# Splitting the per-group output store into two half-group DMAs, with a new count on the `stored` semaphore

A Trainium2 kernel in raw Bass, reviewed for correctness before it was run.

## The reference

~~~python
import numpy as np
import jax
import jax.numpy as jnp
def _softmax(x, axis=-1):
    return jax.nn.softmax(x, axis=axis)
def _gelu(x):
    return jax.nn.gelu(x, approximate=True)
def _silu(x):
    return jax.nn.silu(x)
def _sigmoid(x):
    return jax.nn.sigmoid(x)
def _layernorm(x, axis=-1, eps=1e-05):
    m = jnp.mean(x, axis=axis, keepdims=True)
    v = jnp.var(x, axis=axis, keepdims=True)
    return (x - m) / jnp.sqrt(v + eps)
def _scatter_add(tgt, idx, src, axis=0):
    return tgt.at[idx].add(src)
def _segment_sum(src, seg, n):
    return jax.ops.segment_sum(src, seg, n)
kernel_name = 'mk_flamingo_gated_d1_seqx_r8_996d9e'
def setup_inputs(seed: int=0):
    np.random.seed(seed)
    _w = jnp.asarray
    def _rec_inputs():
        import jax
        import jax.numpy as jnp
        _rk = jax.random.key(seed)
        x = 7.22e-05 + 1 * jax.random.normal(jax.random.fold_in(_rk, 1), (64, 128, 128), jnp.float32)
        _lenS = 128 - jax.random.randint(jax.random.fold_in(_rk, 7), (64,), 0, max(1, 128 // 4) + 1, jnp.int32)
        _lenS2 = 120 - jax.random.randint(jax.random.fold_in(_rk, 8), (64,), 0, max(1, 120 // 4) + 1, jnp.int32)
        _ctx_768P = jax.random.normal(jax.random.fold_in(_rk, 11), (64, 16, 96), jnp.float32)
        _ctx_768c = jax.random.dirichlet(jax.random.fold_in(_rk, 511), 0.3 * jnp.ones((16,), jnp.float32), (64, 120))
        _ctx_768t = jnp.einsum('bsk,bkd->bsd', _ctx_768c, _ctx_768P)
        _ctx_768t = _ctx_768t * jax.lax.rsqrt(jnp.mean(jnp.square(_ctx_768t)) + 1e-12) * 0.953939
        ctx_768 = -0.000191848 + 0.999787 * (_ctx_768t + 0.3 * jax.random.normal(jax.random.fold_in(_rk, 611), (64, 120, 96), jnp.float32))
        _g = jax.random.normal(jax.random.fold_in(_rk, 9001), (2, 1), jnp.float32)
        _g = jnp.sign(_g) * jnp.maximum(jnp.abs(_g), 1.0) + (_g == 0) * 1.0
        g_xattn = _g[0]
        g_ffn = _g[1]
        return (x, ctx_768, g_xattn, g_ffn)
    x, ctx_768, g_xattn, g_ffn = _rec_inputs()
    def _L0_xattn_setup():
        import math
        import jax, jax.numpy as jnp
        import numpy as np
        B, SQ, SKV = (4, 256, 256)
        D_EMBED, D_CROSS, D_ATT, N_HEADS = (128, 96, 128, 16)
        D_HEAD = D_ATT // N_HEADS
        def _split_heads(t):
            b, s, _ = t.shape
            return t.reshape(b, s, N_HEADS, D_HEAD).transpose(0, 2, 1, 3)
        key = jax.random.key(seed)
        ks = jax.random.split(key, 10)
        s_e = 1.0 / math.sqrt(D_EMBED)
        s_c = 1.0 / math.sqrt(D_CROSS)
        s_a = 1.0 / math.sqrt(D_ATT)
        return {'x': jax.random.normal(ks[0], (B, SQ, D_EMBED), jnp.float32), 'y': jax.random.normal(ks[1], (B, SKV, D_CROSS), jnp.float32), 'Wq': jax.random.normal(ks[2], (D_EMBED, D_ATT), jnp.float32) * s_e, 'bq': jax.random.normal(ks[3], (D_ATT,), jnp.float32) * 0.01, 'Wk': jax.random.normal(ks[4], (D_CROSS, D_ATT), jnp.float32) * s_c, 'bk': jax.random.normal(ks[5], (D_ATT,), jnp.float32) * 0.01, 'Wv': jax.random.normal(ks[6], (D_CROSS, D_ATT), jnp.float32) * s_c, 'bv': jax.random.normal(ks[7], (D_ATT,), jnp.float32) * 0.01, 'Wo': jax.random.normal(ks[8], (D_ATT, D_EMBED), jnp.float32) * s_a, 'bo': jax.random.normal(ks[9], (D_EMBED,), jnp.float32) * 0.01}
    _L0_xattn_all = _L0_xattn_setup()
    _L0_xattn_in = {k: v for k, v in _L0_xattn_all.items() if k in ('Wq', 'bq', 'Wk', 'bk', 'Wv', 'bv', 'Wo', 'bo')}
    del _L0_xattn_all
    def _L0_ffn_setup():
        import jax, jax.numpy as jnp
        import numpy as np
        DIM = 128
        HEADS = 16
        HD = DIM // HEADS
        M = 32
        E = 4
        K = 2
        HID = 256
        MID = 256
        LB = 0.01
        EPS = 1.1920929e-07
        def _rms(x, w):
            return x * jax.lax.rsqrt(jnp.mean(x * x, axis=-1, keepdims=True) + EPS) * w
        def _gelu(x):
            return jax.nn.gelu(x, approximate=False)
        key = jax.random.key(seed)
        ks = jax.random.split(key, 20)
        d = DIM
        w = lambda k, s: jax.random.normal(k, s, jnp.float32) * 0.02
        return {'x': jax.random.normal(ks[0], (4, 128, d), jnp.float32), 'n1_w': jnp.ones((d,), jnp.float32), 'n2_w': jnp.ones((d,), jnp.float32), 'wq': w(ks[1], (d, d)), 'wk': w(ks[2], (d, d)), 'wv': w(ks[3], (d, d)), 'wo': w(ks[4], (d, d)), 'qn_w': jnp.ones((HD,), jnp.float32), 'kn_w': jnp.ones((HD,), jnp.float32), 'gate_w': w(ks[5], (E, d)), 'e0_up': w(ks[6], (HID, d)), 'e0_down': w(ks[7], (d, HID)), 'e1_w1': w(ks[8], (HID, d)), 'e1_w2': w(ks[9], (HID, d)), 'e1_down': w(ks[10], (d, HID)), 'e2_l1': w(ks[11], (MID, d)), 'e2_l2': w(ks[12], (HID, MID)), 'e2_l3': w(ks[13], (MID, HID)), 'e2_l4': w(ks[14], (d, MID)), 'e3_down': w(ks[15], (d, d)), 'e3_up': w(ks[16], (HID, d)), 'e3_out': w(ks[17], (d, HID))}
    _L0_ffn_all = _L0_ffn_setup()
    _L0_ffn_in = {k: v for k, v in _L0_ffn_all.items() if k in ('n1_w', 'n2_w', 'wq', 'wk', 'wv', 'wo', 'qn_w', 'kn_w', 'gate_w', 'e0_up', 'e0_down', 'e1_w1', 'e1_w2', 'e1_down', 'e2_l1', 'e2_l2', 'e2_l3', 'e2_l4', 'e3_down', 'e3_up', 'e3_out')}
    del _L0_ffn_all
    return {'x': x, 'ctx_768': ctx_768, 'g_xattn': g_xattn, 'g_ffn': g_ffn, 'L0_xattn_Wq': _L0_xattn_in['Wq'], 'L0_xattn_bq': _L0_xattn_in['bq'], 'L0_xattn_Wk': _L0_xattn_in['Wk'], 'L0_xattn_bk': _L0_xattn_in['bk'], 'L0_xattn_Wv': _L0_xattn_in['Wv'], 'L0_xattn_bv': _L0_xattn_in['bv'], 'L0_xattn_Wo': _L0_xattn_in['Wo'], 'L0_xattn_bo': _L0_xattn_in['bo'], 'L0_ffn_n1_w': _L0_ffn_in['n1_w'], 'L0_ffn_n2_w': _L0_ffn_in['n2_w'], 'L0_ffn_wq': _L0_ffn_in['wq'], 'L0_ffn_wk': _L0_ffn_in['wk'], 'L0_ffn_wv': _L0_ffn_in['wv'], 'L0_ffn_wo': _L0_ffn_in['wo'], 'L0_ffn_qn_w': _L0_ffn_in['qn_w'], 'L0_ffn_kn_w': _L0_ffn_in['kn_w'], 'L0_ffn_gate_w': _L0_ffn_in['gate_w'], 'L0_ffn_e0_up': _L0_ffn_in['e0_up'], 'L0_ffn_e0_down': _L0_ffn_in['e0_down'], 'L0_ffn_e1_w1': _L0_ffn_in['e1_w1'], 'L0_ffn_e1_w2': _L0_ffn_in['e1_w2'], 'L0_ffn_e1_down': _L0_ffn_in['e1_down'], 'L0_ffn_e2_l1': _L0_ffn_in['e2_l1'], 'L0_ffn_e2_l2': _L0_ffn_in['e2_l2'], 'L0_ffn_e2_l3': _L0_ffn_in['e2_l3'], 'L0_ffn_e2_l4': _L0_ffn_in['e2_l4'], 'L0_ffn_e3_down': _L0_ffn_in['e3_down'], 'L0_ffn_e3_up': _L0_ffn_in['e3_up'], 'L0_ffn_e3_out': _L0_ffn_in['e3_out']}
def reference(x, ctx_768, g_xattn, g_ffn, L0_xattn_Wq, L0_xattn_bq, L0_xattn_Wk, L0_xattn_bk, L0_xattn_Wv, L0_xattn_bv, L0_xattn_Wo, L0_xattn_bo, L0_ffn_n1_w, L0_ffn_n2_w, L0_ffn_wq, L0_ffn_wk, L0_ffn_wv, L0_ffn_wo, L0_ffn_qn_w, L0_ffn_kn_w, L0_ffn_gate_w, L0_ffn_e0_up, L0_ffn_e0_down, L0_ffn_e1_w1, L0_ffn_e1_w2, L0_ffn_e1_down, L0_ffn_e2_l1, L0_ffn_e2_l2, L0_ffn_e2_l3, L0_ffn_e2_l4, L0_ffn_e3_down, L0_ffn_e3_up, L0_ffn_e3_out):
    import jax
    import jax.numpy as jnp
    def _L0_xattn_ref(x, y, Wq, bq, Wk, bk, Wv, bv, Wo, bo):
        import math
        import jax, jax.numpy as jnp
        import numpy as np
        B, SQ, SKV = (4, 256, 256)
        D_EMBED, D_CROSS, D_ATT, N_HEADS = (128, 96, 128, 16)
        D_HEAD = D_ATT // N_HEADS
        def _split_heads(t):
            b, s, _ = t.shape
            return t.reshape(b, s, N_HEADS, D_HEAD).transpose(0, 2, 1, 3)
        q = _split_heads(x @ Wq + bq)
        k = _split_heads(y @ Wk + bk)
        v = _split_heads(y @ Wv + bv)
        scale = 1.0 / math.sqrt(D_HEAD)
        scores = jnp.einsum('bhqd,bhkd->bhqk', q, k) * scale
        weights = jax.nn.softmax(scores, axis=-1)
        out = jnp.einsum('bhqk,bhkd->bhqd', weights, v)
        out = out.transpose(0, 2, 1, 3).reshape(x.shape[0], x.shape[1], D_ATT)
        return out @ Wo + bo
    def _L0_ffn_ref(x, n1_w, n2_w, wq, wk, wv, wo, qn_w, kn_w, gate_w, e0_up, e0_down, e1_w1, e1_w2, e1_down, e2_l1, e2_l2, e2_l3, e2_l4, e3_down, e3_up, e3_out):
        import jax, jax.numpy as jnp
        import numpy as np
        DIM = 128
        HEADS = 16
        HD = DIM // HEADS
        M = 32
        E = 4
        K = 2
        HID = 256
        MID = 256
        LB = 0.01
        EPS = 1.1920929e-07
        def _rms(x, w):
            return x * jax.lax.rsqrt(jnp.mean(x * x, axis=-1, keepdims=True) + EPS) * w
        def _gelu(x):
            return jax.nn.gelu(x, approximate=False)
        B, T, C = x.shape
        h = _rms(x, n1_w)
        heads = lambda w_: (h @ w_.T).reshape(B, T, HEADS, HD).transpose(0, 2, 1, 3)
        q = _rms(heads(wq), qn_w)
        k = _rms(heads(wk), kn_w)
        v = heads(wv)
        scores = jnp.einsum('bhqd,bhkd->bhqk', q, k) * HD ** (-0.5)
        causal = jnp.tril(jnp.ones((T, T), bool))
        scores = jnp.where(causal[None, None], scores, -jnp.inf)
        attn = jax.nn.softmax(scores, axis=-1)
        ao = jnp.einsum('bhqk,bhkd->bhqd', attn, v).transpose(0, 2, 1, 3).reshape(B, T, C) @ wo.T
        ao = ao.at[:, :, :M].set(0.0)
        x = x + ao
        xf = _rms(x, n2_w).reshape(-1, C)
        N = xf.shape[0]
        logits = jnp.nan_to_num(xf @ gate_w.T)
        probs = jax.nn.softmax(logits, axis=-1)
        topv, topi = jax.lax.top_k(probs, K)
        topv = topv / (topv.sum(-1, keepdims=True) + 1e-08)
        wts = jnp.zeros((N, E), x.dtype).at[jnp.arange(N)[:, None], topi].add(topv)
        o0 = _gelu(xf @ e0_up.T) @ e0_down.T
        o1 = jax.nn.silu(xf @ e1_w1.T) * (xf @ e1_w2.T) @ e1_down.T
        o2 = _gelu(_gelu(_gelu(xf @ e2_l1.T) @ e2_l2.T) @ e2_l3.T) @ e2_l4.T
        o3 = _gelu(_gelu(xf @ e3_down.T) @ e3_up.T) @ e3_out.T
        moe = wts[:, 0:1] * o0 + wts[:, 1:2] * o1 + wts[:, 2:3] * o2 + wts[:, 3:4] * o3
        moe = moe.reshape(B, T, C).at[:, :, :M].set(0.0)
        return x + moe
    x = x + jnp.tanh(g_xattn[0]) * _L0_xattn_ref(_layernorm(x, axis=-1), ctx_768, L0_xattn_Wq, L0_xattn_bq, L0_xattn_Wk, L0_xattn_bk, L0_xattn_Wv, L0_xattn_bv, L0_xattn_Wo, L0_xattn_bo)
    x = x + jnp.tanh(g_ffn[0]) * _L0_ffn_ref(_layernorm(x, axis=-1), L0_ffn_n1_w, L0_ffn_n2_w, L0_ffn_wq, L0_ffn_wk, L0_ffn_wv, L0_ffn_wo, L0_ffn_qn_w, L0_ffn_kn_w, L0_ffn_gate_w, L0_ffn_e0_up, L0_ffn_e0_down, L0_ffn_e1_w1, L0_ffn_e1_w2, L0_ffn_e1_down, L0_ffn_e2_l1, L0_ffn_e2_l2, L0_ffn_e2_l3, L0_ffn_e2_l4, L0_ffn_e3_down, L0_ffn_e3_up, L0_ffn_e3_out)
    return x
_drawn_inputs = setup_inputs
def setup_inputs(seed=0):
    import zlib
    import numpy as np
    out = dict(_drawn_inputs(seed))
    spreads = {'L0_ffn_n1_w': (1.0, 0.2),
     'L0_ffn_n2_w': (1.0, 0.6),
     'L0_ffn_qn_w': (1.0, 0.6),
     'L0_ffn_kn_w': (1.0, 0.6)}
    factors = {'L0_xattn_bq': 8.0,
     'L0_xattn_bk': 64.0,
     'L0_xattn_bv': 6.3,
     'L0_xattn_bo': 6.232,
     'L0_ffn_e1_w1': 4.113,
     'L0_ffn_e1_w2': 4.036,
     'L0_ffn_e1_down': 4.044,
     'L0_ffn_e2_l1': 8.0,
     'L0_ffn_e2_l2': 8.0,
     'L0_ffn_e2_l3': 8.0,
     'L0_ffn_e2_l4': 8.0,
     'L0_ffn_e3_down': 8.0,
     'L0_ffn_e3_up': 8.0,
     'L0_ffn_e3_out': 8.0,
     'L0_ffn_e0_up': 8.0,
     'L0_ffn_e0_down': 8.0}
    for name, (base, spread) in spreads.items():
        noise = np.random.default_rng([zlib.crc32(name.encode()), seed]).standard_normal(out[name].shape)
        drawn = base * np.exp(spread * noise) if base else spread * noise
        out[name] = jnp.asarray(drawn.astype(out[name].dtype))
    for name, factor in factors.items():
        out[name] = (out[name] * factor).astype(out[name].dtype)
    return out
~~~

## The kernel before

This version passed the check below.

Parts that the change does not touch are left out, as marked.

~~~python
from contextlib import ExitStack
import numpy as np
import concourse.bass as bass
from concourse import mybir
F32 = mybir.dt.float32
BF16 = mybir.dt.bfloat16
F32R = mybir.dt.float32r
ALU = mybir.AluOpType
ACT = mybir.ActivationFunctionType
AX = mybir.AxisListType
P = 128
SEQS = 64
KV = 120
DC = 96
H = 16
HD = 8
E = 4
HID = 256
KEEP = 32
UP = P - KEEP
G = 4
NG = SEQS // G
TOK = G * P
CT = G * KV
HT = 4
NT = H // HT
VW = HD + 1
PACK = 2
VS = PACK * VW
PAIRS = G // 2
SLOTS = 8
SPLIT = 3
HIGH_LOW = {"q": (0, 1, 0), "k": (0, 0, 1)}
LN_EPS = 1e-5
RMS_EPS = 1.1920929e-07
SCALE = float(HD) ** -0.5
MASKED = -1e30
BLOCK = 8
STEEP, SLIGHT = 2.0 ** 17, 8.0
F32_MAX = float(np.finfo(np.float32).max)
WCOLS = [("Wq", P), ("Wk", P), ("Wv", P), ("Wo", P), ("wqk", 2 * P), ("wv", P), ("wo", UP), ("gate", P),
         ("e0_up", HID), ("e1_w1", HID), ("e1_w2", HID), ("e2_l1", HID), ("e2_l2", 2 * HID), ("e2_l3", 2 * HID),
         ("e3_down", P), ("e3_up", HID),
         ("down0", 2 * UP), ("down1", 2 * UP), ("down2", 2 * UP), ("down3", 2 * UP)]
VCOLS = ["bv", "bq", "bk", "n1", "n2", "qn", "kn", "gx", "gf"]
ROWS = ["bo"]
HID_AT = {"e1": 0, "e2_l1": 2, "e0_up": 4, "e3_down": 6, "e2_l2": 0, "e2_l3": 2, "e3_up": 4}
DOWN_OF = {0: "e0_up", 1: "e1", 2: "e2_l3", 3: "e3_up"}
DOWNS = [1, 0, 2, 3]
OP = {"N": "A", "A": "A", "B": "B", "D": "B"}
RINGS = {"w": ["w0", "w1", "w2", "w3"], "s2": ["s2a", "s2b"], "f": ["s2a", "s2b"], "pv": ["pv"], "t": ["t"]}
BANKS = ["w0", "w1", "w2", "w3", "s2a", "s2b", "pv", "t"]
def exact(part, b, first):
    return [(part, "s2", (b, c), "s2") for c in range(first, first + 2)]
def estimate(part, b):
    return [(part, "s1", (b, c), "w") for c in range(NT)]
def values(part, b):
    return [(part, "pv", (b, c), "pv" if b % 2 and c == NT - 1 else None) for c in range(NT)]
def one(part, work, index=0, ring="w"):
    return [(part, work, index, ring)]
def fill(part, name, c, ring="f"):
    return [(part, "fill", (name, c), ring)]
def down(e, half):
    return [("M", "down", (e, half), "w")]
def self_attention():
    return (one("N", "load", 0, None)
            + exact("D", 0, 0) + down(1, 0) + one("B", "qk", 0) + one("B", "qk", 1) + exact("D", 0, 2)
            + down(1, 1) + one("B", "qk", 2) + one("B", "qk", 3)
            + exact("D", 1, 0) + down(0, 0) + estimate("A", 0) + exact("D", 1, 2)
            + one("B", "squares", 0, None) + values("D", 0)
            + exact("D", 2, 0) + down(0, 1) + estimate("A", 1) + exact("D", 2, 2)
            + values("D", 1) + one("B", "sums", 0, None)
            + exact("D", 3, 0) + one("D", "oT", 0, "t") + estimate("A", 2) + exact("D", 3, 2)
            + values("D", 2) + one("D", "nT", 0, "t") + one("B", "root", 0, None))
def second_experts():
    return (fill("M", "e2_l2", 0) + one("D", "wo", 0, "t") + one("B", "scale", 0, None) + fill("M", "e2_l2", 1)
            + values("D", 3) + estimate("A", 3) + fill("M", "e3_up", 0) + one("D", "oT", 1, "t") + fill("M", "e3_up", 1)
            + one("N", "stats", 0, None)
            + one("D", "nT", 1, "t") + one("A", "mT") + fill("M", "e2_l3", 0) + one("D", "wo", 1, "t")
            + one("D", "out", 0, None) + one("D", "squares", 0, None) + one("N", "norm", 0, None) + one("B", "qT") + one("B", "kT")
            + fill("M", "e2_l3", 1, "w"))
def cross_attention():
    return (exact("A", 0, 0) + one("B", "v") + exact("A", 0, 2) + down(2, 0) + one("N", "xT")
            + exact("A", 1, 0) + down(2, 1) + estimate("B", 0) + exact("A", 1, 2)
            + one("D", "norm", 0, None) + one("B", "init", 0, None) + one("B", "copy", 0, None) + values("A", 0)
            + exact("A", 2, 0) + down(3, 0) + estimate("B", 1) + exact("A", 2, 2)
            + values("A", 1) + down(3, 1) + one("M", "store", 0, None) + one("D", "xfT")
            + exact("A", 3, 0) + one("A", "oT", 0, "t") + estimate("B", 2) + exact("A", 3, 2)
            + values("A", 2) + one("D", "logits") + one("A", "nT", 0, "t"))
def first_experts():
    return (fill("D", "e1_w1", 0, "w") + one("A", "wo", 0, "t") + fill("D", "e1_w2", 0, "w") + values("A", 3)
            + one("D", "gates", 0, None) + fill("D", "e1_w1", 1, "w") + one("A", "oT", 1, "t") + fill("D", "e1_w2", 1, "w")
            + one("A", "nT", 1, "t") + fill("D", "e2_l1", 0) + one("A", "wo", 1, "t") + one("A", "stats", 0, None)
            + one("N", "base", 0, None) + estimate("B", 3) + fill("D", "e2_l1", 1) + fill("D", "e3_down", 0) + one("N", "q")
            + one("D", "gates", 1, None) + one("A", "norm", 0, None) + one("B", "mT") + one("N", "v") + one("N", "k")
            + fill("D", "e0_up", 0) + one("A", "hT") + one("D", "gates", 2, None) + fill("D", "e0_up", 1, "w")
            + one("D", "gates", 3, None) + one("D", "gates", 4, None))
def slot_of(part, b, c):
    return (("AD".index(part) * G + b) * NT + c) % SLOTS
SCHEDULE = self_attention() + second_experts() + cross_attention() + first_experts()
def bank_of_each_use():
    at, out = dict.fromkeys(RINGS, 0), {}
    for part, work, index, ring in SCHEDULE:
        if ring:
            out[part, work, index] = RINGS[ring][at[ring] % len(RINGS[ring])]
            at[ring] += 1
    return out
BANK = bank_of_each_use()
def uses_before(parts, key=None):
    n = dict.fromkeys(BANKS, 0)
    for part, work, index, ring in SCHEDULE:
        if (part, work, index) == key:
            break
        if ring and part in parts:
            n[BANK[part, work, index]] += 1
    return n
PARTS = "NABDM"
RAMP = [(-1, "N"), (0, "NA"), (1, "NAB"), (2, "NABD")]
LOOP = (3, NG - 1)
TAIL = [(NG - 1, "ABDM"), (NG, "BDM"), (NG + 1, "DM"), (NG + 2, "M")]
class Step:
    def __init__(self, t, parts):
        self.t, self.parts = t, parts
        self.works = [(p, w, i) for p, w, i, _ in SCHEDULE if p in parts]
        self.before = {k: uses_before(parts, k)[BANK[k]] for k in self.works if k in BANK}
        full = uses_before(PARTS)
        self.base = dict.fromkeys(BANKS, 0)
        for t0, p in RAMP + TAIL:
            if parts == PARTS or t0 >= t:
                continue
            for b, n in uses_before(p).items():
                self.base[b] += n
# ... lines 133 to 140 left out
    def first(self, part):
        return self.parts != PARTS and self.group(part) == 0
    def fills(self, *key):
        return self.base[BANK[key]] + self.before[key] + 1
    def drains(self, sources, fill=None):
        uses = {}
        for key in sources:
            uses[BANK[key]] = max(uses.get(BANK[key], 0), self.before[key] + 1)
        if fill is not None:
            uses[BANK[fill]] = max(uses.get(BANK[fill], 0), self.before[fill])
        pairs = [(bank, self.base[bank] + n) for bank, n in uses.items()]
        return [(bank, n) for bank, n in pairs if not isinstance(n, int) or n > 0]
# ... lines 153 to 167 left out
def build(nc, x, ctxT, weights, vcols, rows, out):
    ctx = ExitStack()
    with ctx:
        def sb(name, shape, dt=F32):
            return ctx.enter_context(nc.sbuf_tensor(name, shape, dt))
        def sem(name):
            return ctx.enter_context(nc.semaphore(name))
        psum = {b: ctx.enter_context(nc.psum_tensor(f"ps_{b}", [P, 512], F32)) for b in BANKS}
        filled = {b: sem(f"filled_{b}") for b in BANKS}
        drained = {b: sem(f"drained_{b}") for b in BANKS}
        W = sb("W", [P, sum(n for _, n in WCOLS)])
# ... lines 179 to 191 left out
        rms_eps = sb("rms_eps", [P, G])
        one = sb("one", [P, 1])
        tick = sb("tick", [P, 1])
        lower = sb("lower", [P, E * E])
        above = sb("above", [P, 1, P], BF16)
        causal = {o: sb("causal_" + o, [P, P], BF16) for o in "qk"}
        of_head, pick = sb("of_head", [P, NT, HT]), sb("pick", [P, HT])
        xt, xb, xn, x1, xc, x2, yb, ym, hb = (sb(n, [P, G, P]) for n in ("xt", "xb", "xn", "x1", "xc", "x2", "yb", "ym", "hb"))
        ctT = sb("ctT", [DC, CT])
        xnT, xfT = (sb(n, [P, TOK]) for n in ("xnT", "xfT"))
        hT = sb("hT", [P, TOK])
        keys = {"A": KV, "B": P}
        xf = sb("xf", [P, G, P])
        split = {o: sb("split_" + o, [P, 2, TOK], F32R) for o in "qk"}
        scratch = {p + o: nc.dram_tensor(f"scratch_{p}{o}", [P * SPLIT, TOK], F32, kind="Internal").ap() for p in "AB" for o in "qk"}
# ... lines 207 to 211 left out
        VB = {p: sb("V" + p, [P, G * H * VS + VW]) for p in "AB"}
        V = {p: VB[p][:, VW:VW + G * H * VS].rearrange("p (n e) -> p n e", e=VS) for p in "AB"}
# ... lines 214 to 223 left out
        sq = sb("sq", [P, G, 2 * P])
        sqM = xf
        probs = sb("probs", [P, SLOTS, TOK])
        th, tu = hid[:, 5], hid[:, 4]
        stA, stB = sb("stA", [P, G, 6]), sb("stB", [P, G, 6])
        mvA, mvB = sb("mvA", [P, G, 2]), sb("mvB", [P, G, 2])
        veA, veB = sb("veA", [P, G]), sb("veB", [P, G])
        rsA = sb("rsA", [P, G])
        rB = sb("rB", [P, 6, G])
        hs, hr = sb("hs", [P, 2 * H * G]), sb("hr", [P, 2 * H * G])
        ssM, msM, rM = sb("ssM", [P, G]), sb("msM", [P, G]), sb("rM", [P, G])
        lg = sb("lg", [P, 8, G, E])
        sm = sb("sm", [P, 5, G])
        cmp = sb("cmp", [P, 2, G, E, E])
        gates = sb("gates", [P, G, E])
        const_loaded, weights_loaded = sem("const_loaded"), sem("weights_loaded")
        a_cleared, b_cleared = sem("a_cleared"), sem("b_cleared")
        setup_pe, bias_ready = sem("setup_pe"), sem("bias_ready")
        setup_dve, setup_pool, setup_act = sem("setup_dve"), sem("setup_pool"), sem("setup_act")
        setup_pool_chain = sem("setup_pool_chain")
        x_loaded, ctx_loaded, stored = sem("x_loaded"), sem("ctx_loaded"), sem("stored")
        kd_ready = {p: sem("kd_ready" + p) for p in "AB"}
        stacks_loaded = {p: sem("stacks_loaded" + p) for p in "AB"}
        m_loaded = {p: sem("m_loaded" + p) for p in "AB"}
        cast_ready = {p: sem("cast_ready" + p) for p in "AB"}
        high_ready = {o: sem("high_ready_" + o) for o in "qk"}
        split_stored = {o: sem("split_stored_" + o) for o in "qk"}
        a_stats, a_rstd, xn_ready, x1_base = (sem(n) for n in ("a_stats", "a_rstd", "xn_ready", "x1_base"))
        x1_copied, b_stats, b_pow, b_rs, hb_ready = (sem(n) for n in ("x1_copied", "b_stats", "b_pow", "b_rs", "hb_ready"))
        x2_ready, sq_ready, hs_ready, root_ready, hr_ready, qk_ready = (sem(n) for n in ("x2_ready", "sq_ready", "hs_ready", "root_ready", "hr_ready", "qk_ready"))
        y_ready = sem("y_ready")
        m_sq, m_ms, m_r, xf_ready, kept = (sem(n) for n in ("m_sq", "m_ms", "m_r", "xf_ready", "kept"))
        gate_step, gate_exp, silu_tanh = (sem(n) for n in ("gate_step", "gate_exp", "silu_tanh"))
        rden_ready = {p: sem("rden_ready" + p) for p in "AB"}
        masked = sem("masked")
        causal_ready, causal_chain = sem("causal_ready"), sem("causal_chain")
        GROUP_STACKS, GROUP_M, USE_STORED = 16 * 2 * HT, 16 * HT, 16 * SPLIT
        def uses_of_split(st, part):
            g = st.group(part)
            if part == "N":
                return 0 if st.first("N") else 2 * g - 1
            return min(2 * g + 2, 2 * NG - 1) if isinstance(g, int) else 2 * g + 2
        SETUP_DVE, SETUP_POOL, SETUP_ACT = 1, 1, 1
        GATE_STEPS = 16
        CONSTANTS = 32
        block = ctx.enter_context(nc.Block())
        @block.sync
        def _(sp):
            sp.dma_start(vc[:], vcols).then_inc(const_loaded, 16)
            sp.dma_start(bo, rows).then_inc(const_loaded, 16)
            def store_split(st, part, to, o):
                key = (part, {"N": o, "B": o + "T"}[part], 0)
                sp.wait_ge(drained[BANK[key]], st.fills(*key))
                width = G * keys[to] if o == "k" else TOK
                rows3 = scratch[to + o].rearrange("(p s) t -> p s t", s=SPLIT)
                for s in range(SPLIT):
                    sp.dma_start(rows3[:, s, 0:width], split[o][:, HIGH_LOW[o][s], 0:width].bitcast(F32)).then_inc(split_stored[o], 16)
            def load_stacks(st, part, to):
                n = uses_of_split(st, part)
                sp.wait_ge(split_stored["q"], n * USE_STORED + USE_STORED)
                sp.wait_ge(split_stored["k"], n * USE_STORED + USE_STORED)
                rows = HD * SPLIT
                for j in range(HT):
                    at = slice(32 * j, 32 * j + rows)
                    q, k = (scratch[to + o].rearrange("(c j r) t -> j r c t", j=HT, r=rows)[j] for o in "qk")
                    sp.dma_start(qd[to][at, j, :, :].bitcast(F32), q).then_inc(stacks_loaded[to], 16)
                    sp.dma_start(kst[to][at, :, :].bitcast(F32), k[:, :, 0:G * keys[to]]).then_inc(stacks_loaded[to], 16)
            def step(st):
                for part, work, index in st.works:
                    g = st.group(part)
                    if (part, work) == ("N", "load"):
                        if not st.first("N"):
                            sp.wait_ge(xn_ready, g)
                            sp.wait_ge(x1_base, g)
                            sp.wait_ge(kd_ready["A"], g)
                        sp.dma_start(xt[:], x[bass.ds(g * G, G), :, :].rearrange("b t d -> t b d")).then_inc(x_loaded, 16)
                        sp.dma_start(ctT[:], ctxT[:, bass.ds(g * CT, CT)]).then_inc(ctx_loaded, 16)
                    elif (part, work) == ("N", "k"):
                        if st.parts == "N":
                            sp.wait_ge(setup_dve, SETUP_DVE)
                        store_split(st, "N", "A", "q")
                        store_split(st, "N", "A", "k")
                        if st.parts == "N":
                            sp.wait_ge(a_cleared, 1)
                        else:
                            sp.wait_ge(filled[BANK["A", "s2", (G - 1, NT - 1)]], st.fills("A", "s2", (G - 1, NT - 1)))
                        load_stacks(st, "N", "A")
                    elif (part, work) == ("B", "kT"):
                        store_split(st, "B", "B", "q")
                        store_split(st, "B", "B", "k")
                        if st.first("B"):
                            sp.wait_ge(b_cleared, 1)
                        else:
                            sp.wait_ge(filled[BANK["D", "s2", (G - 1, NT - 1)]], st.fills("D", "s2", (G - 1, NT - 1)))
                        load_stacks(st, "B", "B")
                    elif (part, work) == ("M", "store"):
                        for bank, n in st.drains([("M", "down", (DOWNS[-1], half)) for half in range(PAIRS)]):
                            sp.wait_ge(drained[bank], n)
                        sp.dma_start(out[bass.ds(g * G, G), :, :].rearrange("b t d -> t b d"), ym[:]).then_inc(stored, 16)
                    elif work == "mT":
                        sp.wait_ge(drained[BANK[part, "mT", 0]], st.fills(part, "mT", 0))
                        for j in range(HT):
                            row = 32 * j + HD * SPLIT
                            sp.dma_start(qd[part][row:row + 1, j, :, :].rearrange("p c (b q) -> p (c b) q", b=G).bitcast(F32),
                                         mTr[part][j * NT * G:(j + 1) * NT * G, :].bitcast(F32)).then_inc(m_loaded[part], 16)
            run_steps(sp, step)
            sp.wait_ge(stored, NG * 16)
        @block.gpsimd
        def _(pool):
            chain = [0]
            def link(ins):
                chain[0] += 1
                ins.then_inc(setup_pool_chain, 1)
                pool.wait_ge(setup_pool_chain, chain[0])
            link(pool.memset(identf[:], 0.0))
            link(pool.affine_select(out=identf[:], in_=identf[:], compare_op=ALU.not_equal, fill=1.0, base=0,
                                    pattern=[[-1, P]], channel_multiplier=1))
            link(pool.tensor_copy(identb[:], identf[:]))
            link(pool.memset(above[:], 0.0))
            link(pool.affine_select(out=above[:], in_=above[:], compare_op=ALU.is_ge, fill=MASKED, base=0,
                                    pattern=[[0, 1], [-1, P]], channel_multiplier=1))
            link(pool.memset(neg_half[:], -0.5))
            link(pool.memset(rms_eps[:], RMS_EPS))
            link(pool.memset(one[:], 1.0))
            link(pool.memset(lower[:], 0.0))
            for e in range(E):
                if e:
                    link(pool.memset(lower[:, e * E:e * E + e], 1.0))
            link(pool.memset(of_head[:], 1.0))
            link(pool.affine_select(out=of_head[:], in_=of_head[:], compare_op=ALU.is_ge, fill=0.0, base=0,
                                    pattern=[[-32, NT], [-HD, HT]], channel_multiplier=1))
            link(pool.affine_select(out=of_head[:], in_=of_head[:], compare_op=ALU.is_ge, fill=0.0, base=HD - 1,
                                    pattern=[[32, NT], [HD, HT]], channel_multiplier=-1))
            link(pool.tensor_tensor(pick[:], of_head[:, 0], of_head[:, 1], ALU.add))
            link(pool.tensor_tensor(pick[:], pick[:], of_head[:, 2], ALU.add))
            link(pool.tensor_tensor(pick[:], pick[:], of_head[:, 3], ALU.add))
            link(pool.memset(VB["A"][:], 0.0))
            link(pool.memset(VB["B"][:], 0.0))
            pool.memset(V["A"][:, :, HD:VW], 1.0)
            link(pool.memset(V["B"][:, :, HD:VW], 1.0))
            pool.memset(rB[:], 0.0).then_inc(setup_pool, 1)
            pool.wait_ge(setup_pool, 1)
            ones = one[:].rearrange("p (a b) -> p a b", a=1).to_broadcast([P, G, P])
            def causal_factors():
                made = [0]
                def then(ins):
                    made[0] += 1
                    ins.then_inc(causal_chain, 1)
                    pool.wait_ge(causal_chain, made[0])
                def keep(tile, base, by_row, by_group, by_column):
                    then(pool.affine_select(out=tile, in_=tile, compare_op=ALU.is_ge, fill=0.0, base=base,
                                            pattern=[[by_group, NT], [by_column, P]], channel_multiplier=by_row))
# ... lines 376 to 399 left out
            def step(st):
                for part, work, index in st.works:
# ... lines 402 to 433 left out
                    elif (part, work) == ("N", "base"):
# ... lines 435 to 437 left out
                        else:
                            last = ("A", "wo", PAIRS - 1)
                            pool.wait_ge(drained[BANK[last]], st.fills(*last))
                        pool.tensor_tensor(xb[:], xt[:], gxbo[:].rearrange("p (a d) -> p a d", a=1).to_broadcast([P, G, P]),
                                           ALU.add).then_inc(x1_base, 1)
                        if st.first("N"):
                            causal_factors()
                    elif (part, work) == ("D", "s2") and index[1] % 2:
                        b, c = index
                        slot = slot_of(part, b, c - 1)
                        tile = probs[:, slot:slot + 2, :].rearrange("p s (h q) -> p (s h) q", h=HT)
                        for bank, n in st.drains([("D", "s2", (b, c - 1)), ("D", "s2", index)]):
                            pool.wait_ge(drained[bank], n)
                        n = b * NT // 2 + c // 2
                        if n or not st.first("D"):
                            pool.wait_ge(masked, g * (G * NT // 2) + n)
                        pool.tensor_tensor(tick[:], one[:], one[:], ALU.mult)
                        pool.affine_select(out=tile, in_=tile, compare_op=ALU.is_ge, fill=0.0, base=0,
                                           pattern=[[0, 2 * HT], [1, P]], channel_multiplier=-1).then_inc(masked, 1)
# ... lines 457 to 462 left out
        def _(act):
# ... lines 464 to 467 left out
            def queries_or_keys(st, part, to, o, **affine):
                key = (part, {"N": o, "B": o + "T"}[part], 0)
                width = G * keys[to] if o == "k" else TOK
                bank = psum[BANK[key]][:, 0:width]
                act.wait_ge(filled[BANK[key]], st.fills(*key))
                nc.scalar.activation((qTb if o == "q" else kTb)[to][:], bank, ACT.Identity, **affine).then_inc(cast_ready[to], 1)
                n = uses_of_split(st, part)
# ... lines 475 to 477 left out
            def step(st):
                for part, work, index in st.works:
# ... lines 480 to 482 left out
                    if (part, work) == ("N", "xT"):
                        act.wait_ge(full, st.fills(*key))
                        nc.scalar.activation(xnT[:], bank[:], ACT.Copy).then_inc(done, 1)
                    elif (part, work) == ("N", "q"):
# ... lines 487 to 494 left out
                    elif (part, work) == ("D", "xfT"):
                        act.wait_ge(full, st.fills(*key))
                        nc.scalar.activation(xfT[:], bank[:], ACT.Identity, scale=col["n2"]).then_inc(done, 1)
                    elif (part, work) == ("N", "v"):
                        act.wait_ge(full, st.fills(*key))
                        nc.scalar.activation(V["A"][0:KV, :, 0:HD],
                                             bank[0:KV, :].rearrange("p (n d) -> p n d", d=HD), ACT.Copy).then_inc(done, 1)
                    elif (part, work) == ("A", "hT"):
                        act.wait_ge(full, st.fills(*key))
                        nc.scalar.activation(hT[:], bank[:], ACT.Identity, scale=col["n1"]).then_inc(done, 1)
                    elif (part, work) == ("B", "qk"):
                        act.wait_ge(full, st.fills(*key))
                        nc.scalar.activation(qk[:, index, :], bank[:, 0:2 * P], ACT.Copy).then_inc(done, 1)
                    elif (part, work) == ("B", "v"):
                        act.wait_ge(full, st.fills(*key))
                        nc.scalar.activation(V["B"][:, :, 0:HD],
                                             bank[:].rearrange("p (n d) -> p n d", d=HD), ACT.Copy).then_inc(done, 1)
# ... lines 512 to 521 left out
                    elif work == "mT":
                        act.wait_ge(full, st.fills(*key))
                        nc.scalar.activation(mTr[OP[part]][:], bank[0:G * H, 0:P], ACT.Copy).then_inc(done, 1)
                    elif work == "fill" and index[0] == "e1_w1":
                        if index[1]:
                            for b, n in st.drains([("D", "fill", ("e1_w1", index[1] - 1))]):
                                act.wait_ge(drained[b], n)
                        act.wait_ge(full, st.fills(*key))
                        nc.scalar.activation(th, bank[:], ACT.Tanh, scale=0.5).then_inc(silu_tanh, 1)
                    elif work == "fill" and index[0] in HID_AT:
                        if index == ("e0_up", 0):
                            for b, n in st.drains([("D", "fill", ("e1_w1", 1)), ("D", "fill", ("e1_w2", 1))]):
                                act.wait_ge(drained[b], n)
                        act.wait_ge(full, st.fills(*key))
                        nc.scalar.activation(hid[:, HID_AT[index[0]] + index[1], :], bank[:], ACT.Gelu).then_inc(done, 1)
                    elif work == "s2":
                        k = keys[OP[part]]
                        act.wait_ge(full, st.fills(*key))
                        nc.scalar.activation(probs[0:k, slot_of(part, *index), :], bank[0:k, :], ACT.Exp,
                                             scale=SCALE if part == "A" else 1.0).then_inc(done, 1)
                    elif work == "pv" and key in BANK:
                        act.wait_ge(full, st.fills(*key))
                        nc.scalar.activation(oT[:], bank[:], ACT.Copy).then_inc(done, 1)
                    elif work == "nT":
                        act.wait_ge(full, st.fills(*key))
                        nc.scalar.activation(onT[:], bank[:, 0:2 * P], ACT.Copy).then_inc(done, 1)
            run_steps(act, step)
        @block.vector
        def _(dve):
            def statistics(src, stats_of, mv, ve, stats, g):
# ... lines 552 to 559 left out
                dve.wait_ge(stats, g * 3 + 2)
                nc.vector.tensor_scalar(ve[:], mv[:, :, 1], LN_EPS, None, ALU.add).then_inc(stats, 1)
            def low_part(st, part, to, o, affine, scalar):
                key = (part, {"N": o, "B": o + "T"}[part], 0)
                width = G * keys[to] if o == "k" else TOK
                dve.wait_ge(high_ready[o], uses_of_split(st, part) + 1)
                nc.vector.scalar_tensor_tensor(out=split[o][:, 1, 0:width], in0=psum[BANK[key]][:, 0:width], scalar=scalar,
                                               in1=split[o][:, 0, 0:width].bitcast(F32), op0=affine, op1=ALU.subtract)\
                    .then_inc(drained[BANK[key]], 1)
            def block_diagonal_keys(part, to, g):
                dve.wait_ge(cast_ready[to], g * 2 + 2)
# ... lines 571 to 573 left out
            def step(st):
                for part, work, index in st.works:
# ... lines 576 to 581 left out
                    elif (part, work) == ("N", "norm"):
# ... lines 583 to 587 left out
                        if st.parts == "N":
# ... lines 589 to 591 left out
                            dve.wait_ge(bias_ready, 1)
                            nc.vector.tensor_scalar(gxbo[:], gxbo[:], gx, None, ALU.mult).then_inc(bias_ready, 1)
                    elif (part, work) == ("A", "stats"):
                        for b, n in st.drains([("A", "wo", u) for u in range(PAIRS)]):
# ... lines 596 to 637 left out
                    elif (part, work) == ("D", "logits"):
                        logits = bank[:].rearrange("p (b e) -> p b e", b=G)[:, :, 0:E]
                        dve.wait_ge(full, st.fills(*key))
                        nc.vector.tensor_scalar(lg[:, 0], logits, 0.0, F32_MAX, ALU.max, ALU.min)
                        nc.vector.tensor_scalar(lg[:, 1], logits, 0.0, -F32_MAX, ALU.min, ALU.max).then_inc(done, 1)
                    elif (part, work) == ("D", "gates"):
                        choose_experts(st, g, index)
                    elif work == "s1":
                        b, c = index
                        k = keys[OP[part]]
                        dve.wait_ge(full, st.fills(*key))
                        nc.vector.tensor_reduce(mneg[OP[part]][:, :, c, b],
                                                bank[:, 0:HT * k].rearrange("p (h k) -> p h k", h=HT),
                                                AX.X, ALU.max, negate=True).then_inc(done, 1)
                    elif work == "fill" and index[0] == "e1_w2":
# ... lines 653 to 658 left out
                        nc.vector.scalar_tensor_tensor(out=tu, in0=th, scalar=1.0, in1=psum[u][:],
                                                       op0=ALU.add, op1=ALU.mult).then_inc(drained[u], 1)
                        dve.wait_ge(drained[u], st.fills("D", "fill", ("e1_w1", c)))
                        dve.wait_ge(full, st.fills(*key))
                        nc.vector.scalar_tensor_tensor(out=hid[:, HID_AT["e1"] + c, :], in0=tu, scalar=0.5, in1=bank[:],
                                                       op0=ALU.mult, op1=ALU.mult).then_inc(done, 1)
                    elif work == "down":
# ... lines 666 to 668 left out
                        if index == (DOWNS[0], 0):
                            if not st.first("M"):
                                dve.wait_ge(stored, g * 16)
                            dve.wait_ge(y_ready, g + 1)
                            nc.vector.tensor_copy(ym[:, :, 0:KEEP], yb[:, :, 0:KEEP])
                        elif n:
                            for b, v in st.drains([("M", "down", (DOWNS[n - 1], half))]):
                                dve.wait_ge(drained[b], v)
                        dve.wait_ge(full, st.fills(*key))
                        for i in range(2):
                            b = 2 * half + i
# ... lines 680 to 683 left out
                    elif work == "oT":
                        dve.wait_ge(full, st.fills(*key))
                        v = bank[:].rearrange("p (n w) -> p n w", w=32)[:, :, 0:VS].rearrange("p n (i e) -> p n i e", e=VW)
                        r = rden[:].rearrange("p (n i a) -> p n i a", i=PACK, a=1)
                        nc.vector.reciprocal(r, v[:, :, :, HD:VW]).then_inc(rden_ready[OP[part]], 1)
                        dve.wait_ge(rden_ready[OP[part]], g * PAIRS + index + 1)
                        nc.vector.tensor_tensor(on[:].rearrange("p (n i d) -> p n i d", i=PACK, d=HD), v[:, :, :, 0:HD],
                                                r.to_broadcast([P, 2 * H // PACK, PACK, HD]), ALU.mult).then_inc(done, 1)
                    elif work == "wo" and part == "A":
                        if index == 0:
                            dve.wait_ge(x1_base, g + 1)
                            if not st.first("A"):
                                dve.wait_ge(x1_copied, g)
                        dve.wait_ge(full, st.fills(*key))
                        two = slice(2 * index, 2 * index + 2)
                        nc.vector.scalar_tensor_tensor(out=x1[:, two, :], in0=bank[:, 0:2 * P].rearrange("p (s d) -> p s d", s=2),
                                                       scalar=gx, in1=xb[:, two, :], op0=ALU.mult, op1=ALU.add).then_inc(done, 1)
                    elif work == "wo":
                        dve.wait_ge(full, st.fills(*key))
                        two = slice(2 * index, 2 * index + 2)
                        nc.vector.tensor_tensor(x2[:, two, KEEP:P], bank[:, 0:2 * UP].rearrange("p (s d) -> p s d", s=2),
# ... lines 705 to 711 left out
            def choose_experts(st, g, piece):
# ... lines 713 to 719 left out
                if piece == 0:
                    spot = BANK["D", "logits", 0]
                    dve.wait_ge(drained[spot], st.fills("D", "logits", 0))
                    link(nc.vector.tensor_tensor(lg[:, 4], lg[:, 0], lg[:, 1], ALU.add))
                    link(nc.vector.tensor_reduce(sm[:, 0], lg[:, 4], AX.X, ALU.max, negate=True))
# ... lines 725 to 758 left out
            dve.wait_ge(setup_act, SETUP_ACT)
            nc.vector.tensor_scalar(qns[:], col["qn"], SCALE, None, ALU.mult).then_inc(setup_dve, 1)
            dve.wait_ge(setup_dve, 1)
            dve.wait_ge(setup_pool, SETUP_POOL)
            run_steps(dve, step)
        @block.tensor
        def _(pe):
# ... lines 766 to 770 left out
            def transposes(st, key, of, n, sources=()):
                for b, v in st.drains(sources, key):
                    pe.wait_ge(drained[b], v)
                for b in range(n):
                    ins = nc.tensor.transpose(psum[BANK[key]][:, b * P:(b + 1) * P], of(b), identf[:])
                ins.then_inc(filled[BANK[key]], 1)
            def step(st):
                for part, work, index in st.works:
# ... lines 779 to 826 left out
                    elif work == "s1" and index[1] == NT - 1:
# ... lines 828 to 844 left out
                        for c in range(NT):
                            rows = slice(c * 32, c * 32 + 32)
                            mm(tile[c], qTb[p][rows, b * P:(b + 1) * P], kd[p][rows, :, b * k:(b + 1) * k],
                               start=p == "A", stop=True).then_inc(filled[BANK[tiles[c]]], 1)
                    elif work == "mT":
                        for b, v in st.drains([(part, "s1", (G - 1, NT - 1)), (part, "s1", (G - 1, NT - 2))], key):
# ... lines 851 to 923 left out
                    elif work == "fill":
                        name, c = index
                        for b, v in st.drains([("D", "xfT", 0)], key):
                            pe.wait_ge(drained[b], v)
                        mm(bank[:], w[name][:, c * P:(c + 1) * P], xfT[:], start=True, stop=True).then_inc(done, 1)
            run_steps(pe, step)
def kernel(**inputs):
# ... lines 931 to 951 left out
    cols = {"bv": packed(a["bv"]), "bq": a["bq"], "bk": a["bk"], "n1": f["n1_w"], "n2": f["n2_w"], "qn": _np.tile(f["qn_w"], H),
            "kn": _np.tile(f["kn_w"], H), "gx": _np.repeat(i["g_xattn"], P), "gf": _np.repeat(i["g_ffn"], P)}
# ... lines 954 to 961 left out
    args = [nc.dram_tensor(f"in_{n}", v.shape, mybir.dt.from_np(v.dtype), kind="ExternalInput").ap() for n, v in arrays.items()]
    o = nc.dram_tensor("out_x", (SEQS, P, P), F32, kind="ExternalOutput").ap()
# ... lines 964 to 967 left out
~~~

## The change

The result of each group of four sequences used to leave in one DMA, issued after both halves of the last expert's down projection had drained. This version issues one store per half, so the first two sequences go out as soon as `("M", "down", (3, 0))` is drained, while the second half is still being computed. Each store waits only for its own half, moves two sequences of `ym`, and adds 16 to `stored`. A constant `GROUP_STORED = 16 * PAIRS` gives the total per group, and the end of the kernel waits for `NG * GROUP_STORED`.

~~~diff
--- before.py
+++ after.py
@@ -82,10 +82,10 @@
 def cross_attention():
     return (exact("A", 0, 0) + one("B", "v") + exact("A", 0, 2) + down(2, 0) + one("N", "xT")
             + exact("A", 1, 0) + down(2, 1) + estimate("B", 0) + exact("A", 1, 2)
             + one("D", "norm", 0, None) + one("B", "init", 0, None) + one("B", "copy", 0, None) + values("A", 0)
-            + exact("A", 2, 0) + down(3, 0) + estimate("B", 1) + exact("A", 2, 2)
-            + values("A", 1) + down(3, 1) + one("M", "store", 0, None) + one("D", "xfT")
+            + exact("A", 2, 0) + down(3, 0) + one("M", "store", 0, None) + estimate("B", 1) + exact("A", 2, 2)
+            + values("A", 1) + down(3, 1) + one("M", "store", 1, None) + one("D", "xfT")
             + exact("A", 3, 0) + one("A", "oT", 0, "t") + estimate("B", 2) + exact("A", 3, 2)
             + values("A", 2) + one("D", "logits") + one("A", "nT", 0, "t"))
 def first_experts():
     return (fill("D", "e1_w1", 0, "w") + one("A", "wo", 0, "t") + fill("D", "e1_w2", 0, "w") + values("A", 3)
@@ -265,8 +265,9 @@
             return min(2 * g + 2, 2 * NG - 1) if isinstance(g, int) else 2 * g + 2
         SETUP_DVE, SETUP_POOL, SETUP_ACT = 1, 1, 1
         GATE_STEPS = 16
         CONSTANTS = 32
+        GROUP_STORED = 16 * PAIRS
         block = ctx.enter_context(nc.Block())
         @block.sync
         def _(sp):
             sp.dma_start(vc[:], vcols).then_inc(const_loaded, 16)
@@ -316,19 +317,20 @@
                         else:
                             sp.wait_ge(filled[BANK["D", "s2", (G - 1, NT - 1)]], st.fills("D", "s2", (G - 1, NT - 1)))
                         load_stacks(st, "B", "B")
                     elif (part, work) == ("M", "store"):
-                        for bank, n in st.drains([("M", "down", (DOWNS[-1], half)) for half in range(PAIRS)]):
-                            sp.wait_ge(drained[bank], n)
-                        sp.dma_start(out[bass.ds(g * G, G), :, :].rearrange("b t d -> t b d"), ym[:]).then_inc(stored, 16)
+                        last = ("M", "down", (DOWNS[-1], index))
+                        sp.wait_ge(drained[BANK[last]], st.fills(*last))
+                        sp.dma_start(out[bass.ds(g * G + 2 * index, 2), :, :].rearrange("b t d -> t b d"),
+                                     ym[:, 2 * index:2 * index + 2]).then_inc(stored, 16)
                     elif work == "mT":
                         sp.wait_ge(drained[BANK[part, "mT", 0]], st.fills(part, "mT", 0))
                         for j in range(HT):
                             row = 32 * j + HD * SPLIT
                             sp.dma_start(qd[part][row:row + 1, j, :, :].rearrange("p c (b q) -> p (c b) q", b=G).bitcast(F32),
                                          mTr[part][j * NT * G:(j + 1) * NT * G, :].bitcast(F32)).then_inc(m_loaded[part], 16)
             run_steps(sp, step)
-            sp.wait_ge(stored, NG * 16)
+            sp.wait_ge(stored, NG * GROUP_STORED)
         @block.gpsimd
         def _(pool):
             chain = [0]
             def link(ins):
~~~

## The check

The check is the build for the chip, then a run in the instruction-level simulator with its race detector on. The run must end, and the outputs must be finite and agree with the reference within bounds. The ways it can end:

A. it passes
B. a data race: two accesses to the same memory (SBUF, PSUM or DRAM) that nothing orders, a PSUM bank conflict among them
C. a semaphore race: a wait that different increments can meet, or an increment or clear that is not ordered with a wait and can change what the wait sees
D. deadlock or hang: instructions wait on each other for ever, whether the build finds the cycle, the simulator stops, or the run times out
E. NaN or inf turns up in an output or on the way
F. wrong values: finite, but they differ from the reference by more than the check allows
G. a read of memory that was never written or still holds another tile's data, or an access out of bounds
H. the build refuses the kernel: no space, an operand or instruction that the hardware rules do not allow, or a check of the builder such as low-precision accumulation
I. the chip stops the program with an error

## The review, before the run

**Least trusted: reuse of `ym` behind `stored`.** VectorE writes `ym`, and the SP queue's DMAs read it. Before the next group's first write, VectorE runs `dve.wait_ge(stored, g * 16)` in the `down` branch. The change does not touch that line.

Each group now adds 32 to `stored`: two DMAs, each with `.then_inc(stored, 16)`. Only SP's final wait uses `GROUP_STORED`. Group g of M needs every store of groups 0 to g-1, which is 32g.

| g | VectorE waits for | needed |
|---|---|---|
| 0 | 0 | 0 |
| 1 | 16 | 32 |
| 2 | 32 | 64 |
| 15 | 240 | 480 |

At g = 1 the value 16 can come from store 0 or from store 1 of group 0. Store 1 is issued after `drained` of `down (3, 1)`, and nothing makes SP wait for store 0 first. The two completions are therefore unordered. The Trainium skill's DMA page says that completion is not FIFO per issuing engine, and that two in-flight DMAs sharing one semaphore make an intermediate value ambiguous.

From g = 2 on, the threshold can be met entirely by older groups. The wait then says nothing about the latest stores.

**Does something else order the write?** The first write is `nc.vector.tensor_copy(ym[:, :, 0:KEEP], yb[:, :, 0:KEEP])`, which covers all four sequences.
- It comes before `dve.wait_ge(full, ...)`, so PE's later waits on stack or row loads do not cover it.
- `y_ready` belongs to D's output of the previous step, scheduled in `second_experts`, ahead of both stores.
- Between store 1 and this copy, the visible VectorE work waits on PE, ACT and Pool results, and none of those waits visibly depends on a DMA issued after store 1. Even FIFO completion on the SP queue would not close the gap.

In time the stores are probably long finished, so the numbers would likely be right. A checker working on order rather than time still has two findings. The wait at 16 can be met by either increment. The copy into `ym[:, 2:4, 0:KEEP]` is also unordered with store 1's read. The ambiguous wait comes first in VectorE's stream, so a semaphore report is slightly more likely than a data-race report.

**Checked and found safe**
- SP's wait before each store, `sp.wait_ge(drained[BANK[last]], st.fills(*last))`, gives base + before + 1, the same number `drains` gave for that key.
- Earlier experts' contributions to a half precede its last drain: VectorE runs in order and waits on `("M", "down", (DOWNS[n - 1], half))`.
- Store 0 reads `ym[:, 0:2]` while `down (3, 1)` writes sequences 2 and 3 (`b = 2 * half + i`). The bytes are disjoint.
- Shapes agree: `out[bass.ds(g * G + 2 * index, 2)]` rearranged is [128, 2, 128], matching `ym[:, 2 * index:2 * index + 2]`. The two DRAM regions are disjoint.
- The final wait is 16 × 32 = 512, which equals all increments.
- `store` entries have ring `None`, so `BANK`, `before` and `base` do not move. No PSUM bank changes hands.
- Deadlock: `down (3, 0)` needs nothing that SP issues later in the step, and the VectorE threshold is too low, not too high.
- Numerics, dtypes and initialisation are unchanged.

Chances: A 6%, B 37%, C 52%, D 1%, E 0.5%, F 2%, G 0.5%, H 0.5%, I 0.5%.
Forecast: C.

## The result

The version failed with a semaphore race.

~~~text
SemaphoreRace: DVE (I-2443) waits for semaphore $128 stored >= 16, which can be met by SP (I-292) (incremented it to 16) and also by SP (I-302) (incremented it to 32): on hardware the wait may pass after either.
~~~

## The repair

A later version passed the same check. Against the failing version:

~~~diff
--- before.py
+++ after.py
@@ -664,19 +664,19 @@
                         dve.wait_ge(full, st.fills(*key))
                         nc.vector.scalar_tensor_tensor(out=hid[:, HID_AT["e1"] + c, :], in0=tu, scalar=0.5, in1=bank[:],
                                                        op0=ALU.mult, op1=ALU.mult).then_inc(done, 1)
                     elif work == "down":
                         e, half = index
                         n = DOWNS.index(e)
                         y = yb if n == 0 else ym
                         if index == (DOWNS[0], 0):
                             if not st.first("M"):
-                                dve.wait_ge(stored, g * 16)
+                                dve.wait_ge(stored, g * GROUP_STORED)
                             dve.wait_ge(y_ready, g + 1)
                             nc.vector.tensor_copy(ym[:, :, 0:KEEP], yb[:, :, 0:KEEP])
                         elif n:
                             for b, v in st.drains([("M", "down", (DOWNS[n - 1], half))]):
                                 dve.wait_ge(drained[b], v)
                         dve.wait_ge(full, st.fills(*key))
                         for i in range(2):
                             b = 2 * half + i
                             ins = nc.vector.scalar_tensor_tensor(
~~~

## Why

**The fault.** Before the change each group sent its result with one DMA, so `stored` rose by 16 per group. VectorE's `dve.wait_ge(stored, g * 16)` then meant that all stores of groups 0 to g-1 had finished.

The change issues two DMAs per group. Each carries `.then_inc(stored, 16)`, so a group adds 32. SP's last line was moved to the new total, `sp.wait_ge(stored, NG * GROUP_STORED)`, which is 16 × 32 = 512. VectorE's wait in the `down` branch kept the old factor and lies outside the diff.

**How the message arises.** The value 16 in `stored >= 16` comes from g = 1, the first positive threshold.
- By then group 0 has two stores. Store 0 waits for `drained` of `("M", "down", (3, 0))`, and store 1 waits for that of `(3, 1)`.
- `cross_attention()` places store 0 before store 1, and SP runs its work in order. The increments to 16 and 32 are therefore those of store 0 and store 1 of group 0. They match the tool's SP (I-292) and SP (I-302).
- SP does not wait on store 0's completion before it issues store 1, so either DMA may finish first.

VectorE can therefore pass 16 after store 0 alone or after store 1 alone. That is the ambiguity the message names.

**What the wait protects.** It is followed by `nc.vector.tensor_copy(ym[:, :, 0:KEEP], yb[:, :, 0:KEEP])`, which writes all four sequences of `ym`. If the wait passes on one store, the other half of `ym` may still be being read. From g = 2 the shortfall covers whole groups: the wait asks for 32 while 64 is needed, and both stores of group 0 alone supply 32.

**The repair.** Its only changed line is `dve.wait_ge(stored, g * GROUP_STORED)`. At g = 1 it waits for 32, which needs both stores of group 0.

It is also exact from above. Store 0 of group g waits for a drain that VectorE produces only after this wait in its own order. No increment of group g can then exist when the wait is tested, so at most 32g can have arrived and the wait needs all of it. No smaller subset of the increments meets the threshold.

This is a cure and not only silence, because the copy into `ym` is now ordered after every earlier store's read of `ym`. The version with this one line passed the check.

**What did not need mending.** The repair leaves these as they were:
- the split schedule entries;
- the half-group slices of `ym` and `out`;
- SP's single-key wait `sp.wait_ge(drained[BANK[last]], st.fills(*last))`;
- the final wait.

**What is not settled.** The semaphore report is the only one printed. Whether the checker would also have reported the copy against a store's read of `ym`, and whether any output would have been wrong, is not run.

## On a chip

It could do harm: the Trainium skill's DMA page says completion is not first-in-first-out per issuing engine, and that two in-flight DMAs sharing a semaphore make its intermediate values ambiguous. By the code, VectorE could then put the next group's first 32 columns into `ym` while a store still reads it. Much scheduled work lies between the last store and that copy, so how often this would happen is not shown.

## The review in hindsight

The review named the fault and the right letter. The deciding step was to look outside the diff for the other reader of `stored`. It set "Only SP's final wait uses `GROUP_STORED`" beside the unchanged `dve.wait_ge(stored, g * 16)`, then tabulated 16 against 32 at g = 1.

The next step was also needed. It saw that SP does not wait for store 0 before issuing store 1, so the threshold of 16 can be met by either. That is the substance of the tool's sentence.

The choice between B and C rested on the ambiguous wait standing before the copy into `ym` in VectorE's order. The result agrees with that choice. The data race it put at 37% is the consequence of the same short wait, and no run above shows whether the checker would have reported it next.

## What to carry to other kernels

When one DMA is split into several on the same semaphore, list every wait on that semaphore on every engine and recompute each threshold, including waits the diff does not show. A wait for part of what may be in flight does not tell which transfer has landed, because DMAs need not complete in issue order. Check whether each threshold equals the full sum of the increments that can have been issued by then; where it is less, find what orders those transfers, or give each transfer in flight its own semaphore. A correct final wait says nothing about the waits inside the loop.
